# Two fused layer norms and a tanh-weight matmul with residual

A Trainium2 kernel in raw Bass for eight cores, and a series of changes to it. Each change is traced through the code, then its result is given.

Each of eight cores takes 1024 token rows as eight tiles of 128. The softmax runs over one element, so the attention step reduces exactly to `x + 2*LN(x)`, and vector folds both layer norms into a scale and a bias per row, held in `cf`. Scalar, vector and GpSimd normalize the four 1024-column chunks of a tile into `h2b`; the tensor engine transposes them through `ptr[0]` and `ptr[1]`, and scalar copies them into `h2T`. Scalar also applies tanh to weight pieces that sync loads through a ring of four buffers, and the tensor engine accumulates groups of 16 pieces in six PSUM banks, in the order of `tensor_order()`. Vector evicts each group with residual and bias, and hand-placed semaphores such as `s_tr`, `s_eA`, `s_cf`, `s_grp` and `s_ev` order all of it.

## The reference

~~~python
import numpy as np
import jax
import jax.numpy as jnp
def _softmax(x, axis=-1):
    return jax.nn.softmax(x, axis=axis)
def _gelu(x):
    return jax.nn.gelu(x, approximate=True)
def _silu(x):
    return jax.nn.silu(x)
def _sigmoid(x):
    return jax.nn.sigmoid(x)
def _layernorm(x, axis=-1, eps=1e-5):
    m = jnp.mean(x, axis=axis, keepdims=True)
    v = jnp.var(x, axis=axis, keepdims=True)
    return (x - m) / jnp.sqrt(v + eps)
def _scatter_add(tgt, idx, src, axis=0):
    return tgt.at[idx].add(src)
def _segment_sum(src, seg, n):
    return jax.ops.segment_sum(src, seg, n)
kernel_name = 'mk_seq_preln_d1_jaxref_4096_51372c'
def setup_inputs(seed: int = 0):
    np.random.seed(seed)
    _w = jnp.asarray
    def _L0_attn_setup():
        import jax, jax.numpy as jnp
        import numpy as np
        B, C, L = (64, 512, 4096)
        key = jax.random.key(seed)
        x = jax.random.normal(key, (B, C, L), dtype=jnp.float32)
        return {'x': x}
    _L0_attn_in = _L0_attn_setup()
    def _L0_ffn_setup():
        import jax, jax.numpy as jnp
        import numpy as np
        B, S, DIN, DOUT = (4, 2048, 4096, 4096)
        key = jax.random.key(seed)
        k1, k2, k3 = jax.random.split(key, 3)
        x = jax.random.normal(k1, (B, S, DIN), dtype=jnp.float32)
        bound_w = 1.0 / np.sqrt(DIN)
        weight = jax.random.uniform(k2, (DOUT, DIN), minval=-bound_w, maxval=bound_w, dtype=jnp.float32)
        bias = jax.random.uniform(k3, (DOUT,), minval=-bound_w, maxval=bound_w, dtype=jnp.float32)
        kk = jnp.asarray(1.0, dtype=jnp.float32)
        aa = jnp.asarray(1.0, dtype=jnp.float32)
        return {'x': x, 'weight': weight, 'bias': bias, 'kk': kk, 'aa': aa}
    _L0_ffn_in = _L0_ffn_setup()
    _d = {
        "L0_attn_x": _L0_attn_in["x"],
        "L0_ffn_weight": _L0_ffn_in["weight"],
        "L0_ffn_bias": _L0_ffn_in["bias"],
        "L0_ffn_kk": _L0_ffn_in["kk"],
        "L0_ffn_aa": _L0_ffn_in["aa"],
    }
    _x0 = _d["L0_attn_x"]
    _d["L0_attn_x"] = jax.random.normal(jax.random.fold_in(jax.random.key(seed), 1), (1, 8192, 4096), dtype=_x0.dtype)
    del _x0
    return _d
def reference(L0_attn_x, L0_ffn_weight, L0_ffn_bias, L0_ffn_kk, L0_ffn_aa):
    def _L0_attn_ref(x):
        import jax, jax.numpy as jnp
        import numpy as np
        B, C, L = (64, 512, 4096)
        b, c, l = x.shape
        q = jnp.transpose(x, (2, 0, 1))
        scale = jnp.asarray(c, x.dtype) ** 0.5
        scores = jnp.einsum('lnc,lmc->lnm', q, q) / scale
        prob = jax.nn.softmax(scores, axis=-1)
        msg = jnp.einsum('lnm,lmc->lnc', prob, q)
        return x + jnp.transpose(msg, (1, 2, 0))
    def _L0_ffn_ref(x, weight, bias, kk, aa):
        import jax, jax.numpy as jnp
        import numpy as np
        B, S, DIN, DOUT = (4, 2048, 4096, 4096)
        w_b = aa * jnp.tanh(kk * weight)
        y = jnp.einsum('bsi,oi->bso', x, w_b)
        return y + bias
    x = L0_attn_x
    x = x + _L0_attn_ref(_layernorm(x, axis=-1))
    x = x + _L0_ffn_ref(_layernorm(x, axis=-1), L0_ffn_weight, L0_ffn_bias, L0_ffn_kk, L0_ffn_aa)
    return x
~~~

## The kernel

This version passes the check below.

~~~python
import contextlib
import numpy as np
import ml_dtypes
import concourse.bass as bass
import concourse.mybir as mybir
from concourse.bass_utils import run_bass_kernel_spmd
F32 = mybir.dt.float32
BF16 = mybir.dt.bfloat16
I32 = mybir.dt.int32
AF = mybir.ActivationFunctionType
ALU = mybir.AluOpType
EPS = 1e-5
NCORES = 8
D = 4096
TOK = 1024
NT = TOK // 128
NO = D // 512
PPB = 16
PW = 1024
NCH = 4
CW = D // NCH
RING = 4
NBANK = 6
NRB = 4
RS_MAGIC = float(0x5F1FFFF9)
RS_A = 2.38924456
RS_C = 0.703952253
RS_B = 3.0 / (RS_C * RS_C)
RS_K = 0.5 * RS_C * RS_C * RS_C
_NC_CACHE = {}
ARRIVAL = [("x", 0), ("w", 1), ("x", 1), ("w", 3), ("x", 2), ("w", 3), ("x", 3), ("w", 3),
           ("x", 4), ("w", 3), ("b", 2), ("r", 4), ("x", 5), ("w", 8), ("x", 6), ("w", 6), ("x", 7)]
JOIN = [0, 3, 6, 9, 12, 15]
EARLY = 5
JOIN6 = 4
EVICTED = {6: 5, 7: 6}
JOIN7 = 9
def tensor_order():
    todo = []
    joined = []
    def join(t, ready, filler):
        todo.extend([("T", t, 0), ("T", t, 1)])
        todo.extend(filler[:2])
        todo.append(("T", t, 2))
        todo.extend(filler[2:4])
        todo.append(("T", t, 3))
        todo.extend(filler[4:])
        todo.extend(("U", t, 0, q) for q in ready)
    for p in range(PPB):
        filler = [("U", t, 0, p) for t in joined]
        if p in JOIN:
            t = len(joined)
            join(t, range(p + 1), filler)
            joined.append(t)
        else:
            todo += filler
    for p in range(PPB):
        filler = [("U", t, 1, p) for t in range(EARLY)]
        if p in (JOIN6, JOIN7):
            join(6 if p == JOIN6 else 7, range(PPB), filler)
        else:
            todo += filler
    for ot in range(1, NO):
        for t in range(EARLY if ot == 1 else 0, NT):
            todo += [("U", t, ot, p) for p in range(PPB)]
    return todo
def build_nc():
    nc = bass.Bass("TRN2", target_bir_lowering=False)
    x_h = nc.dram_tensor("x", [TOK, D], F32, kind="ExternalInput")
    w_h = nc.dram_tensor("wpieces", [NO * PPB * 128, PW], F32, kind="ExternalInput")
    br_h = nc.dram_tensor("biasrow", [1, D], F32, kind="ExternalInput")
    kk_h = nc.dram_tensor("kk", [128, 1], F32, kind="ExternalInput")
    aa_h = nc.dram_tensor("aa", [128, 1], F32, kind="ExternalInput")
    id_h = nc.dram_tensor("ident", [128, 128], BF16, kind="ExternalInput")
    y_h = nc.dram_tensor("y", [TOK, D], F32, kind="ExternalOutput")
    es = contextlib.ExitStack()
    def sb(name, shape, dt):
        return es.enter_context(nc.sbuf_tensor(name, shape, dt))
    h2T = sb("h2T", [128, NT * D], BF16)
    wp = [sb(f"wp{i}", [128, PPB * PW], BF16) for i in range(2)]
    xs = [sb(f"xs{i}", [128, D], F32) for i in range(2)]
    h2b = sb("h2b", [128, D], BF16)
    wr = [sb(f"wr{i}", [128, PW], F32) for i in range(RING)]
    rb = [sb(f"rb{i}", [128, 512], F32) for i in range(NRB)]
    outs = [sb(f"outs{i}", [128, 512], F32) for i in range(NRB)]
    bb = [sb(f"bb{i}", [128, 512], F32) for i in range(2)]
    kk = sb("kk_sb", [128, 1], F32)
    aa = sb("aa_sb", [128, 1], F32)
    aak = sb("aak", [128, 1], F32)
    ident = sb("ident_sb", [128, 128], BF16)
    stats = sb("stats", [128, 48], F32)
    mv = [sb(f"mv{i}", [128, 2], F32) for i in range(2)]
    sc = sb("sc", [128, 8], F32)
    late = [h2T[:, (4 + 2 * i) * D:(6 + 2 * i) * D].bitcast(F32) for i in range(2)]
    x_of = [xs[0], xs[1], late[0], late[1], xs[0], xs[1], xs[0], xs[1]]
    before = {4: 0, 5: 1, 6: 4, 7: 5}
    cf = [sb(f"cf{i}", [128, 2], F32) for i in range(2)]
    s1a = sb("s1a", [128, NT], F32)
    b1a = sb("b1a", [128, NT], F32)
    acc = [es.enter_context(nc.psum_tensor(f"acc{i}", [128, 512], F32)) for i in range(NBANK)]
    ptr = [es.enter_context(nc.psum_tensor(f"ptr{i}", [128, CW], BF16)) for i in range(2)]
    def sem(name):
        return es.enter_context(nc.semaphore(name))
    s_const = sem("s_const")
    s_r0 = [sem(f"s_r0{i}") for i in range(NRB)]
    s_b0 = [sem(f"s_b0{i}") for i in range(2)]
    s_nD = sem("s_nD")
    s_x = [[sem(f"s_x{i}_{c}") for c in range(NCH)] for i in range(4)]
    s_w = [sem(f"s_w{i}") for i in range(RING)]
    s_rb = [sem(f"s_rb{i}") for i in range(NRB)]
    s_bb = [sem(f"s_bb{i}") for i in range(2)]
    s_y = [sem(f"s_y{i}") for i in range(NRB)]
    s_z = [sem(f"s_z{i}") for i in range(NRB)]
    s_cf = sem("s_cf")
    s_nA = sem("s_nA")
    s_nP = sem("s_nP")
    s_tr = sem("s_tr")
    s_eA = sem("s_eA")
    s_wt = sem("s_wt")
    s_grp = sem("s_grp")
    s_ev = sem("s_ev")
    todo = tensor_order()
    closed, bank_of, bank_free = [], {}, {}
    free = [(i, 0) for i in range(NBANK)]
    for u in todo:
        if u[0] == "U" and u[3] == 0:
            bank_of[u[1], u[2]], bank_free[u[1], u[2]] = free.pop(0)
        if u[0] == "U" and u[3] == PPB - 1:
            closed.append((u[1], u[2]))
            free.append((bank_of[u[1], u[2]], len(closed)))
    nth = {g: i for i, g in enumerate(closed)}
    last_of = {ot: max(nth[g] for g in closed if g[1] == ot) for ot in range(NO)}
    NG = len(closed)
    norm_of, norm_count = {}, {}
    for t in range(NT):
        for c, e in enumerate("ADPP" if t < 6 else "ADAD"):
            norm_of[t, c] = e, sum(1 for v in norm_of.values() if v[0] == e) + 1
    def wait_normalized(eng, t, c):
        e, n = norm_of[t, c]
        eng.wait_ge({"A": s_nA, "D": s_nD, "P": s_nP}[e], n)
    def normalizes(t, e):
        return [c for c in range(NCH) if norm_of[t, c][0] == e]
    def wait_transposed(eng, t, c):
        eng.wait_ge(s_eA, NCH * t + c + 1)
    block = es.enter_context(nc.Block())
    @block.sync
    def _(sync):
        def load_x(t):
            for c in range(NCH):
                if t in before:
                    wait_normalized(sync, before[t], c)
                sync.dma_start(x_of[t][:, c * CW:(c + 1) * CW],
                               x_h[t * 128:(t + 1) * 128, c * CW:(c + 1) * CW]).then_inc(s_x[t % 4][c], 16)
        def load_w(w):
            if w >= RING:
                sync.wait_ge(s_wt, w - RING + 1)
            sync.dma_start(wr[w % RING][:, :],
                           w_h[w * 128:(w + 1) * 128, :]).then_inc(s_w[w % RING], 16)
        w = 0
        for kind, n in ARRIVAL:
            if kind == "x":
                load_x(n)
            elif kind == "b":
                for o in range(n):
                    sync.dma_start(bb[o][:, :],
                                   bass.AP(br_h, o * 512, [[0, 128], [1, 512]])).then_inc(s_b0[o], 16)
            elif kind == "r":
                for i in range(n):
                    t, ot = closed[i]
                    sync.dma_start(rb[i][:, :], x_h[t * 128:(t + 1) * 128,
                                                    ot * 512:(ot + 1) * 512]).then_inc(s_r0[i], 16)
            else:
                for _ in range(n):
                    load_w(w)
                    w += 1
        while w < NO * PPB:
            load_w(w)
            w += 1
        for i in range(NG - NT, NG):
            t, ot = closed[i]
            sync.wait_ge(s_ev, i + 1)
            sync.dma_start(y_h[t * 128:(t + 1) * 128, ot * 512:(ot + 1) * 512],
                           outs[i % NRB][:, :]).then_inc(s_z[i % NRB], 16)
        for i in range(NRB):
            sync.wait_ge(s_y[i], 16 * ((NG - NT) // NRB))
            sync.wait_ge(s_z[i], 16 * (NT // NRB))
    @block.gpsimd
    def _(gpsimd):
        def normalize(t):
            gpsimd.wait_ge(s_cf, t + 1)
            for c in normalizes(t, "P"):
                if t > 0:
                    gpsimd.wait_ge(s_tr, 4 * (t - 1) + c + 1)
                gpsimd.tensor_scalar(h2b[:, c * CW:(c + 1) * CW], x_of[t][:, c * CW:(c + 1) * CW],
                                     cf[t % 2][:, 0:1], cf[t % 2][:, 1:2],
                                     ALU.mult, ALU.add).then_inc(s_nP, 1)
        def load_bias(ot):
            gpsimd.wait_ge(s_ev, last_of[ot - 2] + 1)
            gpsimd.dma_start(bb[ot % 2][:, :],
                             bass.AP(br_h, ot * 512, [[0, 128], [1, 512]])).then_inc(s_bb[ot % 2], 16)
        def load_res(i):
            t, ot = closed[i]
            gpsimd.wait_ge(s_ev, i - NRB + 1)
            gpsimd.dma_start(rb[i % NRB][:, :],
                             x_h[t * 128:(t + 1) * 128, ot * 512:(ot + 1) * 512]).then_inc(s_rb[i % NRB], 16)
        for t in range(6):
            normalize(t)
        for i in range(NG):
            t, ot = closed[i]
            gpsimd.wait_ge(s_ev, i + 1)
            if i < NG - NT:
                gpsimd.dma_start(y_h[t * 128:(t + 1) * 128, ot * 512:(ot + 1) * 512],
                                 outs[i % NRB][:, :]).then_inc(s_y[i % NRB], 16)
            if i + NRB < NG:
                load_res(i + NRB)
            for o in range(2, NO):
                if last_of[o - 2] == i:
                    load_bias(o)
    @block.vector
    def _(vector):
        def rsqrt(v, y, tmp):
            vector.tensor_scalar(y.bitcast(I32), v.bitcast(I32), -0.5, RS_MAGIC, ALU.mult, ALU.add)
            vector.drain()
            vector.tensor_scalar(tmp, y, y, v, ALU.mult, ALU.mult)
            vector.drain()
            vector.scalar_tensor_tensor(y, tmp, -RS_A, y, ALU.add, ALU.mult)
            vector.drain()
            vector.tensor_scalar(tmp, y, y, v, ALU.mult, ALU.mult)
            vector.drain()
            vector.scalar_tensor_tensor(y, tmp, -RS_B, y, ALU.add, ALU.mult)
            vector.drain()
        def statistics(t):
            for c in range(NCH):
                vector.wait_ge(s_x[t % 4][c], 16 * (t // 4 + 1))
                for j in range(2):
                    k = 2 * c + j
                    vector.bn_stats(stats[:, 6 * k:6 * k + 6], x_of[t][:, 512 * k:512 * (k + 1)])
            vector.drain()
            vector.bn_aggr(mv[t % 2][:, 0:2], stats[:, 0:48])
            vector.drain()
        def coefficients(t):
            p = t % 2
            mean, var = mv[p][:, 0:1], mv[p][:, 1:2]
            v, y, tmp = sc[:, 0:1], sc[:, 1:2], sc[:, 2:3]
            s1 = s1a[:, t:t + 1]
            vector.tensor_scalar(v, var, EPS, None, ALU.add)
            vector.drain()
            rsqrt(v, y, tmp)
            vector.tensor_scalar(s1, y, 2.0 * RS_K, 1.0, ALU.mult, ALU.add)
            vector.drain()
            vector.tensor_scalar(b1a[:, t:t + 1], y, mean, -2.0 * RS_K, ALU.mult, ALU.mult)
            vector.tensor_scalar(tmp, var, s1, s1, ALU.mult, ALU.mult)
            vector.drain()
            vector.tensor_scalar(v, tmp, EPS, None, ALU.add)
            vector.drain()
            rsqrt(v, y, tmp)
            if t >= 2:
                for c in range(NCH):
                    wait_normalized(vector, t - 2, c)
            vector.tensor_scalar(cf[p][:, 0:1], y, s1, aak[:, :], ALU.mult, ALU.mult)
            vector.drain()
            vector.tensor_scalar(cf[p][:, 1:2], cf[p][:, 0:1], mean, -1.0,
                                 ALU.mult, ALU.mult).then_inc(s_cf, 1)
            vector.drain()
            for c in normalizes(t, "D"):
                if t > 0:
                    vector.wait_ge(s_tr, 4 * (t - 1) + c + 1)
                vector.tensor_scalar(h2b[:, c * CW:(c + 1) * CW], x_of[t][:, c * CW:(c + 1) * CW],
                                     cf[p][:, 0:1], cf[p][:, 1:2], ALU.mult, ALU.add).then_inc(s_nD, 1)
        def evict(i):
            t, ot = closed[i]
            r, o = rb[i % NRB], outs[i % NRB]
            if i < NRB:
                vector.wait_ge(s_r0[i], 16)
            else:
                vector.wait_ge(s_rb[i % NRB], 16 * (i // NRB))
            if ot < 2:
                vector.wait_ge(s_b0[ot], 16)
            else:
                vector.wait_ge(s_bb[ot % 2], 16 * (ot // 2))
            vector.scalar_tensor_tensor(r[:, :], r[:, :], s1a[:, t:t + 1], bb[ot % 2][:, :],
                                        ALU.mult, ALU.add)
            vector.drain()
            if i >= NG - NT + NRB:
                vector.wait_ge(s_z[i % NRB], 16 * ((i - NG + NT) // NRB))
            elif i >= NRB:
                vector.wait_ge(s_y[i % NRB], 16 * (i // NRB))
            vector.wait_ge(s_grp, i + 1)
            vector.scalar_tensor_tensor(o[:, :], acc[bank_of[t, ot]][:, :], b1a[:, t:t + 1], r[:, :],
                                        ALU.add, ALU.add).then_inc(s_ev, 1)
        vector.wait_ge(s_const, 48)
        vector.tensor_scalar(aak[:, :], aa[:, :], RS_K, None, ALU.mult)
        done = 0
        for t in range(NT):
            while done < EVICTED.get(t, 0):
                evict(done)
                done += 1
            statistics(t)
            coefficients(t)
        while done < NG:
            evict(done)
            done += 1
    @block.scalar
    def _(scalar):
        def tanh_piece(w):
            ot, p = divmod(w, PPB)
            if p == 0 and ot >= 2:
                scalar.wait_ge(s_grp, last_of[ot - 2] + 1)
            scalar.wait_ge(s_w[w % RING], 16 * (w // RING + 1))
            scalar.activation(wp[ot % 2][:, p * PW:(p + 1) * PW], wr[w % RING][:, :],
                              AF.Tanh, bias=0.0, scale=kk[:, :]).then_inc(s_wt, 1)
        def normalize(t):
            scalar.wait_ge(s_cf, t + 1)
            for c in normalizes(t, "A"):
                if t > 0:
                    scalar.wait_ge(s_tr, 4 * (t - 1) + c + 1)
                scalar.activation(h2b[:, c * CW:(c + 1) * CW], x_of[t][:, c * CW:(c + 1) * CW],
                                  AF.Identity, bias=cf[t % 2][:, 1:2],
                                  scale=cf[t % 2][:, 0:1]).then_inc(s_nA, 1)
        def evict_transposed(t):
            for c in range(NCH):
                scalar.wait_ge(s_tr, 4 * t + c + 1)
                scalar.copy(h2T[:, t * D + c * CW:t * D + (c + 1) * CW],
                            ptr[c % 2][:, :]).then_inc(s_eA, 1)
        scalar.dma_start(ident[:, :], id_h[:, :]).then_inc(s_const, 16)
        scalar.dma_start(kk[:, :], kk_h[:, :]).then_inc(s_const, 16)
        scalar.dma_start(aa[:, :], aa_h[:, :]).then_inc(s_const, 16)
        scalar.wait_ge(s_const, 48)
        w = 0
        tile = 0
        for kind, n in ARRIVAL:
            if kind == "w":
                for _ in range(n):
                    tanh_piece(w)
                    w += 1
                normalize(tile)
                evict_transposed(tile)
                tile += 1
        normalize(tile)
        evict_transposed(tile)
        while w < NO * PPB:
            tanh_piece(w)
            w += 1
    @block.tensor
    def _(tensor):
        tensor.wait_ge(s_const, 48)
        for _ in range(60):
            tensor.matmul(acc[0][:, 0:128], ident[:, :], ident[:, :], start=True, stop=True)
        seen_w = 0
        seen_t = set()
        for u in todo:
            if u[0] == "T":
                _, t, c = u
                wait_normalized(tensor, t, c)
                i = 4 * t + c
                if i >= 2:
                    wait_transposed(tensor, (i - 2) // 4, (i - 2) % 4)
                for q in range(8):
                    mm = tensor.transpose(ptr[i % 2][:, q * 128:(q + 1) * 128],
                                          h2b[:, c * CW + q * 128:c * CW + (q + 1) * 128], ident[:, :])
                mm.then_inc(s_tr, 1)
                continue
            _, t, ot, p = u
            if ot * PPB + p >= seen_w:
                seen_w = ot * PPB + p + 1
                tensor.wait_ge(s_wt, seen_w)
            if (t, p // 4) not in seen_t:
                seen_t.add((t, p // 4))
                wait_transposed(tensor, t, p // 4)
            if p == 0 and bank_free[t, ot]:
                tensor.wait_ge(s_ev, bank_free[t, ot])
            for q in range(2):
                k = 2 * p + q
                mm = tensor.matmul(acc[bank_of[t, ot]][:, :],
                                   h2T[:, t * D + k * 128:t * D + (k + 1) * 128],
                                   wp[ot % 2][:, k * 512:(k + 1) * 512],
                                   start=(k == 0), stop=(k == 2 * PPB - 1))
            if p == PPB - 1:
                mm.then_inc(s_grp, 1)
    es.close()
    return nc
def kernel(L0_attn_x, L0_ffn_weight, L0_ffn_bias, L0_ffn_kk, L0_ffn_aa):
    x = np.asarray(L0_attn_x, np.float32).reshape(8192, D)
    W = np.asarray(L0_ffn_weight, np.float32)
    bias = np.asarray(L0_ffn_bias, np.float32)
    kk_v = np.float32(np.asarray(L0_ffn_kk))
    aa_v = np.float32(np.asarray(L0_ffn_aa))
    wpieces = np.ascontiguousarray(
        W.T.reshape(PPB, 2, 128, NO, 512).transpose(3, 0, 2, 1, 4).reshape(NO * PPB * 128, PW))
    biasrow = np.ascontiguousarray(bias.reshape(1, D))
    kk_b = np.full((128, 1), kk_v, np.float32)
    aa_b = np.full((128, 1), aa_v, np.float32)
    ident = np.eye(128, dtype=ml_dtypes.bfloat16)
    if "nc" not in _NC_CACHE:
        _NC_CACHE["nc"] = build_nc()
    nc = _NC_CACHE["nc"]
    in_maps = []
    for c in range(NCORES):
        in_maps.append({
            "x": x[c * TOK:(c + 1) * TOK, :],
            "wpieces": wpieces,
            "biasrow": biasrow,
            "kk": kk_b,
            "aa": aa_b,
            "ident": ident,
        })
    res = run_bass_kernel_spmd(nc, in_maps, core_ids=list(range(NCORES)))
    out = np.concatenate([np.asarray(r["y"]) for r in res.results], axis=0)
    return out.reshape(1, 8192, D).astype(np.float32, copy=False)
~~~

## The check

Each version is built for the chip and then run in the instruction-level simulator with its race detector on. The run must end, and the outputs must be finite and agree with the reference within bounds. A version can fail by a data race (a PSUM bank conflict among them), a semaphore race, a deadlock, NaN or inf, wrong values, a read of memory that it has not written, or a refusal by the build. The simulator fills memory that was never written with NaN and refuses most reads of bytes that still belong to an earlier tile.

## Change 1, to the kernel above

~~~diff
--- before.py
+++ after.py
@@ -318,10 +318,10 @@
                                   AF.Identity, bias=cf[t % 2][:, 1:2],
                                   scale=cf[t % 2][:, 0:1]).then_inc(s_nA, 1)
         def evict_transposed(t):
-            for c in range(NCH):
+            for c in (0, 2):
                 scalar.wait_ge(s_tr, 4 * t + c + 1)
                 scalar.copy(h2T[:, t * D + c * CW:t * D + (c + 1) * CW],
-                            ptr[c % 2][:, :]).then_inc(s_eA, 1)
+                            ptr[0][:, :]).then_inc(s_eA, 1)
         scalar.dma_start(ident[:, :], id_h[:, :]).then_inc(s_const, 16)
         scalar.dma_start(kk[:, :], kk_h[:, :]).then_inc(s_const, 16)
         scalar.dma_start(aa[:, :], aa_h[:, :]).then_inc(s_const, 16)
~~~

The scalar engine's `evict_transposed` now copies only chunks 0 and 2 of each tile, both from `ptr[0]`, and increments `s_eA` once for each. Two things are to be checked: whether every chunk of `h2T` that the matmuls read is written by some engine, and whether `s_eA` reaches each count `NCH * t + c + 1` that `wait_transposed` asks for.

Scalar's loop `for c in (0, 2):` carries transposed chunks from PSUM into `h2T`. The tensor engine puts chunk `c` in `ptr[i % 2]` with `i = 4 * t + c`, so chunks 1 and 3 go to `ptr[1]`, which the copy no longer reads. They stay uncopied, and the first matmul to read one would be `("U", 0, 0, 4)`.

`s_eA` gets 2 increments per tile, 16 in all, against requests of up to 32. In tile 0, `("T", 0, 2)` asks for 1 and `("T", 0, 3)` for 2; the copies of chunks 0 and 2 meet them, and `s_tr` reaches 4. Pieces 0 to 2 read only chunk 0.

Piece 3 is in `JOIN`, so `("T", 1, 0)` comes next, with `i` at 4, and asks for `s_eA` at 3. Scalar's third increment is the copy of chunk 0 of tile 1, behind `scalar.wait_ge(s_tr, 4 * t + c + 1)`, which is 5. Only `("T", 1, 0)` raises `s_tr` from 4 to 5. Each engine waits for the other, before any matmul reaches an uncopied chunk.

Verdict: it deadlocks.

Result: the version deadlocked.

~~~text
DeadlockException: Deadlock detected!
simulate(): machine quiescent with 5 timeline(s) still parked — deadlock:
  Core 0: ACT waits for PE, PE waits for ACT.
  Core 0: ACT is stuck at I-1556 (EventSemaphore, just before kernel.py:323): s_tr (Sem145) is 4 and must be >= 5. PE I-1980 (Matmult, kernel.py:359) would add 1, but comes 8 instructions after I-1972, where PE is stuck; 27 more instructions would add to it.
  Core 0: PE is stuck at I-1972 (EventSemaphore, just before kernel.py:359): s_eA (Sem146) is 2 and must be >= 3. ACT I-1557 (TensorCopy, kernel.py:323) would add 1, but comes 1 instruction after I-1556, where ACT is stuck; 13 more instructions would add to it.
[cut]
~~~

## Change 2, to the kernel above

~~~diff
--- before.py
+++ after.py
@@ -30,22 +30,21 @@
 _NC_CACHE = {}
 ARRIVAL = [("x", 0), ("w", 1), ("x", 1), ("w", 3), ("x", 2), ("w", 3), ("x", 3), ("w", 3),
            ("x", 4), ("w", 3), ("b", 2), ("r", 4), ("x", 5), ("w", 8), ("x", 6), ("w", 6), ("x", 7)]
-JOIN = [0, 3, 6, 9, 12, 15]
+JOIN = [0, 3, 6, 9, 12]
 EARLY = 5
 JOIN6 = 4
-EVICTED = {6: 5, 7: 6}
 JOIN7 = 9
 def tensor_order():
     todo = []
     joined = []
     def join(t, ready, filler):
         todo.extend([("T", t, 0), ("T", t, 1)])
-        todo.extend(filler[:2])
+        todo.extend(filler[:4])
         todo.append(("T", t, 2))
-        todo.extend(filler[2:4])
+        todo.extend(filler[4:])
+        todo.extend(("U", t, 0, q) for q in ready if q < 4)
         todo.append(("T", t, 3))
-        todo.extend(filler[4:])
-        todo.extend(("U", t, 0, q) for q in ready)
+        todo.extend(("U", t, 0, q) for q in ready if q >= 4)
     for p in range(PPB):
         filler = [("U", t, 0, p) for t in joined]
         if p in JOIN:
@@ -54,6 +53,7 @@
             joined.append(t)
         else:
             todo += filler
+    join(5, range(PPB), [])
     for p in range(PPB):
         filler = [("U", t, 1, p) for t in range(EARLY)]
         if p in (JOIN6, JOIN7):
@@ -116,6 +116,7 @@
     s_nP = sem("s_nP")
     s_tr = sem("s_tr")
     s_eA = sem("s_eA")
+    s_eD = sem("s_eD")
     s_wt = sem("s_wt")
     s_grp = sem("s_grp")
     s_ev = sem("s_ev")
@@ -141,7 +142,7 @@
     def normalizes(t, e):
         return [c for c in range(NCH) if norm_of[t, c][0] == e]
     def wait_transposed(eng, t, c):
-        eng.wait_ge(s_eA, NCH * t + c + 1)
+        eng.wait_ge(s_eA if c % 2 == 0 else s_eD, 2 * t + c // 2 + 1)
     block = es.enter_context(nc.Block())
     @block.sync
     def _(sync):
@@ -241,7 +242,7 @@
         def coefficients(t):
             p = t % 2
             mean, var = mv[p][:, 0:1], mv[p][:, 1:2]
-            v, y, tmp = sc[:, 0:1], sc[:, 1:2], sc[:, 2:3]
+            v, y, tmp, s6 = sc[:, 0:1], sc[:, 1:2], sc[:, 2:3], sc[:, 3:4]
             s1 = s1a[:, t:t + 1]
             vector.tensor_scalar(v, var, EPS, None, ALU.add)
             vector.drain()
@@ -267,6 +268,11 @@
                     vector.wait_ge(s_tr, 4 * (t - 1) + c + 1)
                 vector.tensor_scalar(h2b[:, c * CW:(c + 1) * CW], x_of[t][:, c * CW:(c + 1) * CW],
                                      cf[p][:, 0:1], cf[p][:, 1:2], ALU.mult, ALU.add).then_inc(s_nD, 1)
+        def evict_transposed(t):
+            for c in (1, 3):
+                vector.wait_ge(s_tr, 4 * t + c + 1)
+                vector.tensor_copy(h2T[:, t * D + c * CW:t * D + (c + 1) * CW],
+                                   ptr[1][:, :]).then_inc(s_eD, 1)
         def evict(i):
             t, ot = closed[i]
             r, o = rb[i % NRB], outs[i % NRB]
@@ -292,11 +298,14 @@
         vector.tensor_scalar(aak[:, :], aa[:, :], RS_K, None, ALU.mult)
         done = 0
         for t in range(NT):
-            while done < EVICTED.get(t, 0):
+            upto = todo.index(("T", t, 0))
+            n = sum(1 for u in todo[:upto] if u[0] == "U" and u[3] == PPB - 1)
+            while done < n:
                 evict(done)
                 done += 1
             statistics(t)
             coefficients(t)
+            evict_transposed(t)
         while done < NG:
             evict(done)
             done += 1
@@ -318,10 +327,10 @@
                                   AF.Identity, bias=cf[t % 2][:, 1:2],
                                   scale=cf[t % 2][:, 0:1]).then_inc(s_nA, 1)
         def evict_transposed(t):
-            for c in range(NCH):
+            for c in (0, 2):
                 scalar.wait_ge(s_tr, 4 * t + c + 1)
                 scalar.copy(h2T[:, t * D + c * CW:t * D + (c + 1) * CW],
-                            ptr[c % 2][:, :]).then_inc(s_eA, 1)
+                            ptr[0][:, :]).then_inc(s_eA, 1)
         scalar.dma_start(ident[:, :], id_h[:, :]).then_inc(s_const, 16)
         scalar.dma_start(kk[:, :], kk_h[:, :]).then_inc(s_const, 16)
         scalar.dma_start(aa[:, :], aa_h[:, :]).then_inc(s_const, 16)
~~~

Odd transposed chunks move to the vector engine under `s_eD`, tile 5 joins after the first pass, `join` is reordered, and early evictions are counted from `todo`. Two things are to be checked: whether `s_eA` and `s_eD` counts in `wait_transposed` identify the chunk just copied, and whether each `evict` placed before `coefficients(t)` can get its `s_rb` load without needing that tile's `s_cf`.

Scalar copies chunks 0 and 2 and vector copies chunks 1 and 3, each in tile order with one increment per copy. Chunk `c` of tile `t` is therefore increment `2 * t + c // 2 + 1` of its own semaphore; chunk 3 of tile 1 is the fourth on `s_eD`, and 4 is what the wait asks. These counts identify the chunk.

With 15 gone from `JOIN`, `join(5, range(PPB), [])` stands after the first pass. Groups `(0, 0)` to `(4, 0)` close ahead of `("T", 5, 0)`, so `n` is 5 and vector runs `evict(0)` to `evict(4)` before `coefficients(5)`. The first four wait on `s_r0`, which sync's loads raise. `evict(4)` waits for `s_rb[0]` at 16, which `load_res(4)` raises.

GpSimd issues `load_res(4)` in `for i in range(NG):`, behind `normalize(5)`, which waits for `s_cf` at 6. `s_cf` stands at 5, and the sixth increment is in `coefficients(5)`, behind `evict(4)` on vector. Vector waits for GpSimd and GpSimd for vector.

Verdict: it deadlocks.

Result: the version deadlocked.

~~~text
DeadlockException: Deadlock detected!
simulate(): machine quiescent with 5 timeline(s) still parked — deadlock:
  Core 0: DVE waits for PL, PL waits for DVE.
  Core 0: DVE is stuck at I-967 (EventSemaphore, just before kernel.py:287): s_rb0 (Sem128) is 0 and must be >= 16. PL I-409 (DMACopy, kernel.py:205) would add 16, but comes 8 instructions after I-401, where PL is stuck; 14 more instructions would add to it.
  Core 0: PL is stuck at I-401 (EventSemaphore, just before kernel.py:195): s_cf (Sem142) is 5 and must be >= 6. DVE I-1024 (TensorScalarPtr, kernel.py:263) would add 1, but comes 57 instructions after I-967, where DVE is stuck; 2 more instructions would add to it.
[cut]
~~~

## Change 3, to the kernel above

~~~diff
--- before.py
+++ after.py
@@ -188,14 +188,15 @@
     def _(gpsimd):
         def normalize(t):
             gpsimd.wait_ge(s_cf, t + 1)
-            for c in normalizes(t, "P"):
+            for c in (2, 3):
                 if t > 0:
                     gpsimd.wait_ge(s_tr, 4 * (t - 1) + c + 1)
-                gpsimd.tensor_scalar(h2b[:, c * CW:(c + 1) * CW], x_of[t][:, c * CW:(c + 1) * CW],
+                gpsimd.tensor_scalar(h2b[:, c * CW:(c + 1) * CW], xs[t % 2][:, c * CW:(c + 1) * CW],
                                      cf[t % 2][:, 0:1], cf[t % 2][:, 1:2],
                                      ALU.mult, ALU.add).then_inc(s_nP, 1)
         def load_bias(ot):
-            gpsimd.wait_ge(s_ev, last_of[ot - 2] + 1)
+            if ot >= 2:
+                gpsimd.wait_ge(s_ev, last_of[ot - 2] + 1)
             gpsimd.dma_start(bb[ot % 2][:, :],
                              bass.AP(br_h, ot * 512, [[0, 128], [1, 512]])).then_inc(s_bb[ot % 2], 16)
         def load_res(i):
~~~

The GpSimd `normalize` now loops over chunks 2 and 3 by number and reads `xs[t % 2]` in place of `x_of[t]`, and `load_bias` waits on `s_ev` only when `ot >= 2`. Two things are to be checked: whether chunks 2 and 3 are those that `norm_of` gives GpSimd for every tile it normalizes, and whether `xs[t % 2]` holds tile `t` at each read.

`norm_of` uses "ADPP" for `t < 6`, and GpSimd normalizes `range(6)`, so `normalizes(t, "P")` is `[2, 3]` for each of its tiles. The literal pair names the same chunks and leaves the `s_nP` counts alone. `load_bias` is called with `o` from 2 upward, so its new guard is always true.

`x_of` is `xs[0], xs[1], late[0], late[1], xs[0], xs[1]` for tiles 0 to 5. It agrees with `xs[t % 2]` for tiles 0, 1, 4 and 5, but tiles 2 and 3 lie in `late`. For tile 2, GpSimd reads chunk 2 of `xs[0]`, a buffer that `load_x(4)` refills.

Sync issues that refill of chunk 2 after `wait_normalized(sync, before[t], c)`, which for tile 0 is `s_nP` at 1; GpSimd's read for tile 2 signals `s_nP` 5. GpSimd waits for `s_cf` at 3 and `s_tr` at 7, which cover `s_x[0][2]` at 16 from tile 0, while the refill brings it to 32. Write and read are unordered, and the bytes never belong to tile 2. Tile 3 repeats the fault on `xs[1]`, later in GpSimd's order.

Verdict: it fails with a data race.

Result: the version failed with a data race.

~~~text
RaceCondition: Single-core race (core 0)
READ(xs0) without proper synchronization with prior op WRITE(xs0) that updates s_x0_2 to 32, but this READ only waited on s_x0_2 >= 16. The prior op is SDMA packets on HWDGE queue of SP (qSPDynamicHW) engines 0,1,2,3,4,5,6,7,8,9,10,11,12,13,14,15 (#28 on engine 0).
Prior Instruction I-83 :  SP DMACopy out=[dt.float32@xs0_set+2048:[[4096, 128], [1, 1024]]] in=[dt.float32@x_set+2099200:[[4096, 128], [1, 1024]]] queue=qSPDynamicHW mode=Copy oob_is_err=True cce_op=AluOpType.bypass single_packet=False ant_dge_precooked=True  update:S[s_x0_2]+=16
[cut]
~~~

## Change 4, to the kernel above

~~~diff
--- before.py
+++ after.py
@@ -40,12 +40,12 @@
     joined = []
     def join(t, ready, filler):
         todo.extend([("T", t, 0), ("T", t, 1)])
-        todo.extend(filler[:2])
+        todo.extend(filler[:4])
         todo.append(("T", t, 2))
-        todo.extend(filler[2:4])
+        todo.extend(filler[4:])
+        todo.extend(("U", t, 0, q) for q in ready if q < 4)
         todo.append(("T", t, 3))
-        todo.extend(filler[4:])
-        todo.extend(("U", t, 0, q) for q in ready)
+        todo.extend(("U", t, 0, q) for q in ready if q >= 4)
     for p in range(PPB):
         filler = [("U", t, 0, p) for t in joined]
         if p in JOIN:
@@ -116,6 +116,7 @@
     s_nP = sem("s_nP")
     s_tr = sem("s_tr")
     s_eA = sem("s_eA")
+    s_eD = sem("s_eD")
     s_wt = sem("s_wt")
     s_grp = sem("s_grp")
     s_ev = sem("s_ev")
@@ -141,7 +142,7 @@
     def normalizes(t, e):
         return [c for c in range(NCH) if norm_of[t, c][0] == e]
     def wait_transposed(eng, t, c):
-        eng.wait_ge(s_eA, NCH * t + c + 1)
+        eng.wait_ge(s_eA if c % 2 == 0 else s_eD, 2 * t + c // 2 + 1)
     block = es.enter_context(nc.Block())
     @block.sync
     def _(sync):
@@ -241,7 +242,7 @@
         def coefficients(t):
             p = t % 2
             mean, var = mv[p][:, 0:1], mv[p][:, 1:2]
-            v, y, tmp = sc[:, 0:1], sc[:, 1:2], sc[:, 2:3]
+            v, y, tmp, s6 = sc[:, 0:1], sc[:, 1:2], sc[:, 2:3], sc[:, 3:4]
             s1 = s1a[:, t:t + 1]
             vector.tensor_scalar(v, var, EPS, None, ALU.add)
             vector.drain()
@@ -267,6 +268,11 @@
                     vector.wait_ge(s_tr, 4 * (t - 1) + c + 1)
                 vector.tensor_scalar(h2b[:, c * CW:(c + 1) * CW], x_of[t][:, c * CW:(c + 1) * CW],
                                      cf[p][:, 0:1], cf[p][:, 1:2], ALU.mult, ALU.add).then_inc(s_nD, 1)
+        def evict_transposed(t):
+            for c in (1, 3):
+                vector.wait_ge(s_tr, 4 * t + c + 1)
+                vector.tensor_copy(h2T[:, t * D + c * CW:t * D + (c + 1) * CW],
+                                   ptr[1][:, :]).then_inc(s_eD, 1)
         def evict(i):
             t, ot = closed[i]
             r, o = rb[i % NRB], outs[i % NRB]
@@ -292,11 +298,14 @@
         vector.tensor_scalar(aak[:, :], aa[:, :], RS_K, None, ALU.mult)
         done = 0
         for t in range(NT):
-            while done < EVICTED.get(t, 0):
+            upto = todo.index(("T", t, 0))
+            n = sum(1 for u in todo[:upto] if u[0] == "U" and u[3] == PPB - 1)
+            while done < n:
                 evict(done)
                 done += 1
             statistics(t)
             coefficients(t)
+            evict_transposed(t)
         while done < NG:
             evict(done)
             done += 1
@@ -318,10 +327,10 @@
                                   AF.Identity, bias=cf[t % 2][:, 1:2],
                                   scale=cf[t % 2][:, 0:1]).then_inc(s_nA, 1)
         def evict_transposed(t):
-            for c in range(NCH):
+            for c in (0, 2):
                 scalar.wait_ge(s_tr, 4 * t + c + 1)
                 scalar.copy(h2T[:, t * D + c * CW:t * D + (c + 1) * CW],
-                            ptr[c % 2][:, :]).then_inc(s_eA, 1)
+                            ptr[0][:, :]).then_inc(s_eA, 1)
         scalar.dma_start(ident[:, :], id_h[:, :]).then_inc(s_const, 16)
         scalar.dma_start(kk[:, :], kk_h[:, :]).then_inc(s_const, 16)
         scalar.dma_start(aa[:, :], aa_h[:, :]).then_inc(s_const, 16)
~~~

Odd transposed chunks move to the vector engine under a new `s_eD`, `join` places more matmuls before the last transpose, and early evictions are counted from `todo`. Two things are to be checked: whether the matmuls placed before `("T", t, 3)` get their bank through `s_ev` before vector blocks in `evict_transposed(t)`, and whether `s_eA` and `s_eD` counts match each chunk's copy.

`join` now puts those of pieces 0 to 3 of the joining tile that are in `ready` before `("T", t, 3)`, and vector's `evict_transposed(t)` waits for `s_tr` up to `4 * t + 4`. Groups `(0, 0)` to `(5, 0)` take the six initial banks with `bank_free` 0, so they need no `s_ev`. Group `(6, 0)` takes the bank of `(5, 0)`, the sixth group closed, and needs `s_ev` at 6; groups `(0, 1)` to `(4, 1)`, which also begin before `("T", 6, 3)`, need 1 to 5. Six groups close ahead of `("T", 6, 0)`, so `n` is 6 and vector evicts all six before `coefficients(6)`. For tile 7 both numbers are 7. `evict(4)` can get its `load_res(4)`, because `normalize(5)` needs `s_cf` at 6 and `coefficients(5)` has already given it. No circle forms.

Scalar raises `s_eA` for chunks 0 and 2, vector raises `s_eD` for 1 and 3, two per tile each. Chunk `c` is increment `2 * t + c // 2 + 1` exactly. A transpose waits for number `i - 2`, of the same parity, so its wait names the engine that reads that `ptr`: scalar for `ptr[0]`, vector for `ptr[1]`. Matmuls wait for chunk `p // 4`, the chunk they read.

Verdict: it passes the check.

Result: the version passed the check.

## Change 5, on top of change 4

~~~diff
--- before.py
+++ after.py
@@ -33,7 +33,6 @@
 JOIN = [0, 3, 6, 9, 12, 15]
 EARLY = 5
 JOIN6 = 4
-EVICTED = {6: 5, 7: 6}
 JOIN7 = 9
 def tensor_order():
     todo = []
@@ -142,7 +141,7 @@
     def normalizes(t, e):
         return [c for c in range(NCH) if norm_of[t, c][0] == e]
     def wait_transposed(eng, t, c):
-        eng.wait_ge(s_eA if c % 2 == 0 else s_eD, 2 * t + c // 2 + 1)
+        eng.wait_ge(s_eA, NCH * t + c + 1)
     block = es.enter_context(nc.Block())
     @block.sync
     def _(sync):
~~~

The constant `EVICTED` is deleted, and `wait_transposed` waits on `s_eA` alone, for `NCH * t + c + 1`, with the copies still divided between scalar and vector. Two things are to be checked: whether `s_eA` is incremented often enough to reach every count that `wait_transposed` asks for, and whether an `s_eA` wait orders the tensor engine after vector's copies out of `ptr[1]`.

In the version it starts from, early evictions are bounded by `n` from `todo`, so deleting `EVICTED` alters nothing. Scalar copies chunks 0 and 2 and raises `s_eA` twice per tile, 16 in all, while the new wait asks for up to 32. `("T", 1, 0)` asks for 3, and the third increment is scalar's copy of chunk 0 of tile 1, which needs the `s_tr` that this same transpose raises. That wait can never be met.

An earlier transpose decides, though. `("T", 0, 3)` has `i` at 3 and writes `ptr[1]`, which held chunk 1. It calls `wait_transposed` for chunk 1, now `s_eA` at 2. Scalar's second increment is its copy of chunk 2 out of `ptr[0]`. Vector's copy of chunk 1 out of `ptr[1]` raises `s_eD`, which the tensor engine no longer waits on. Its other wait, `s_nP` at 2, comes from GpSimd and orders nothing after that copy.

The tensor engine may thus overwrite `ptr[1]` while vector reads it. The Trainium skill's page "PSUM — Partial Sum Buffer" states that the hardware does not arbitrate such an overlap. The transpose precedes `("T", 1, 0)`, so the conflict is met before the deadlock.

Verdict: it fails with a data race.

Result: the version failed with a data race.

~~~text
PsumBankConflict: PSUM bank conflict (core 0): PE WRITE(ptr1) and the earlier DVE READ(ptr1) both use PSUM bank 7, partitions 0-31, and nothing orders them: the earlier instruction is DVE instruction #29 and engine PE is only synchronized with DVE instructions through #28. Two engines may not access one 2048-byte PSUM bank within the same 32-partition quadrant at the same time, reads included and whether or not their bytes overlap (here partitions 0-127 on DVE and 0-127 on PE): the bank is one single-ported RAM per partition and the hardware does not arbitrate. On trn2 the NEFF runs to completion and NRT reports TRAINIUM_NC_ERROR_TYPE_PSUM_COLLISION (NRT_EXEC_COMPLETED_WITH_ERR, code 1004), a colliding read can return corrupted data and a colliding Activation or DVE write is mostly dropped; measured for every pairing of a PE write, an Activation read or write and a DVE read or write in one block, clean across quadrants and across banks. Order the two with a semaphore wait, or put them on different banks. (neuron-cc's scheduler fences such pairs, in a pass concourse does not run; Tile serializes the accesses to each PSUM bank.)
[cut]
~~~

## Change 6, on top of change 4

~~~diff
--- before.py
+++ after.py
@@ -33,7 +33,6 @@
 JOIN = [0, 3, 6, 9, 12, 15]
 EARLY = 5
 JOIN6 = 4
-EVICTED = {6: 5, 7: 6}
 JOIN7 = 9
 def tensor_order():
     todo = []
@@ -327,10 +326,10 @@
                                   AF.Identity, bias=cf[t % 2][:, 1:2],
                                   scale=cf[t % 2][:, 0:1]).then_inc(s_nA, 1)
         def evict_transposed(t):
-            for c in (0, 2):
+            for c in range(NCH):
                 scalar.wait_ge(s_tr, 4 * t + c + 1)
                 scalar.copy(h2T[:, t * D + c * CW:t * D + (c + 1) * CW],
-                            ptr[0][:, :]).then_inc(s_eA, 1)
+                            ptr[c % 2][:, :]).then_inc(s_eA, 1)
         scalar.dma_start(ident[:, :], id_h[:, :]).then_inc(s_const, 16)
         scalar.dma_start(kk[:, :], kk_h[:, :]).then_inc(s_const, 16)
         scalar.dma_start(aa[:, :], aa_h[:, :]).then_inc(s_const, 16)
~~~

The constant `EVICTED` is deleted, and the scalar `evict_transposed` again copies all four chunks with an `s_eA` increment each, while vector's copies of chunks 1 and 3 stay. Two things are to be checked: whether `s_eA` at `2 * t + c // 2 + 1` means that chunk `c` of tile `t` is copied, and whether the two engines' accesses to `ptr[1]` and the odd `h2T` chunks are ordered.

Scalar raises `s_eA` four times per tile, for chunks 0, 1, 2 and 3 in turn, while `wait_transposed` still counts two. For tile 0, chunk 0 is asked for at 1, which is right. Chunk 2 is asked for at 2, which scalar's copy of chunk 1 already gives. `("T", 1, 2)` asks for chunk 0 of tile 1 at 3, which scalar's copy of chunk 2 of tile 0 already gives, and could overwrite `ptr[0]` before chunk 0 of tile 1 is copied.

Now `ptr[1]`. In tile 0, scalar's copy of chunk 1 waits for `s_tr` at 2, and vector's copy of chunk 1 waits for `s_tr` at 2 as well. Both read all of `ptr[1]`, one bank of 1024 two-byte columns on 128 partitions, and both write the same 1024 columns of `h2T`. Scalar signals `s_eA` and vector signals `s_eD`; neither waits on the other's signal, so the same transpose releases both together.

The Trainium skill's page "PSUM — Partial Sum Buffer" counts a scalar read beside a vector read of one bank and quadrant as a collision that can return wrong data. `("T", 0, 3)` waits for vector's copy and `("T", 1, 2)` stands behind it, so this pair is met ahead of the miscount.

Verdict: it fails with a data race.

Result: the version failed with a data race.

~~~text
PsumBankConflict: PSUM bank conflict (core 0): DVE READ(ptr1) and the earlier Activation READ(ptr1) both use PSUM bank 7, partitions 0-31, and nothing orders them: the earlier instruction is Activation instruction #7 and engine DVE is only synchronized with Activation instructions through #5. Two engines may not access one 2048-byte PSUM bank within the same 32-partition quadrant at the same time, reads included and whether or not their bytes overlap (here partitions 0-127 on Activation and 0-127 on DVE): the bank is one single-ported RAM per partition and the hardware does not arbitrate. On trn2 the NEFF runs to completion and NRT reports TRAINIUM_NC_ERROR_TYPE_PSUM_COLLISION (NRT_EXEC_COMPLETED_WITH_ERR, code 1004), a colliding read can return corrupted data and a colliding Activation or DVE write is mostly dropped; measured for every pairing of a PE write, an Activation read or write and a DVE read or write in one block, clean across quadrants and across banks. Order the two with a semaphore wait, or put them on different banks. (neuron-cc's scheduler fences such pairs, in a pass concourse does not run; Tile serializes the accesses to each PSUM bank.)
[cut]
~~~
